# A change to a kernel

A Trainium2 kernel in raw Bass. Each change is traced through the code before it is run; then its result is given, and at the end why.

## The inputs

From the reference program:

~~~python
kernel_name = 'mk_adj_resnorm_d1_adj_r2_5cf552'
_drawn_inputs = setup_inputs
def setup_inputs(seed: int=0):
    np.random.seed(seed)
    _w = jnp.asarray
    def _rec_inputs():
        import jax
        import jax.numpy as jnp
        _gk = jax.random.key(seed)
        x = 7.22e-05 + 1 * jax.random.normal(jax.random.fold_in(_gk, 1), (8, 1024, 512), jnp.float32)
        _a = jax.random.bernoulli(jax.random.fold_in(_gk, 2), 0.00390625, (1024, 1024))
        _a = jnp.logical_or(_a, jnp.eye(1024, dtype=bool))
        _af = _a.astype(jnp.float32)
        adj = _af
        return (x, adj)
    x, adj = _rec_inputs()
    def _L0_gnn_setup():
        import jax, jax.numpy as jnp
        import numpy as np
        EPS = 1e-08
        def _row_stochastic_causal(A, causal_mask):
            A = A * causal_mask
            deg = jnp.maximum(A.sum(axis=-1, keepdims=True), EPS)
            return A / deg
        key = jax.random.key(seed)
        k = jax.random.split(key, 5)
        B, N, D = (4, 1024, 512)
        s = 1.0 / np.sqrt(D)
        h = jax.random.normal(k[0], (B, N, D), dtype=jnp.float32)
        W_lang = jax.random.normal(k[1], (D, D), dtype=jnp.float32) * s
        W_grav = jax.random.normal(k[2], (D, D), dtype=jnp.float32) * s
        W_V = jax.random.normal(k[3], (D, D), dtype=jnp.float32) * s
        W_O = jax.random.normal(k[4], (D, D), dtype=jnp.float32) * s
        causal_mask = jnp.tril(jnp.ones((N, N), dtype=jnp.float32))
        gate_logit = jnp.zeros((), jnp.float32)
        log_sigma = jnp.zeros((), jnp.float32)
        return {'h': h, 'causal_mask': causal_mask, 'W_lang': W_lang, 'W_grav': W_grav, 'W_V': W_V, 'W_O': W_O, 'gate_logit': gate_logit, 'log_sigma': log_sigma}
    _L0_gnn_all = _L0_gnn_setup()
    _L0_gnn_in = {k: v for k, v in _L0_gnn_all.items() if k in ('W_lang', 'W_grav', 'W_V', 'W_O', 'gate_logit', 'log_sigma')}
    del _L0_gnn_all
    return {'x': x, 'adj': adj, 'L0_gnn_W_lang': _L0_gnn_in['W_lang'], 'L0_gnn_W_grav': _L0_gnn_in['W_grav'], 'L0_gnn_W_V': _L0_gnn_in['W_V'], 'L0_gnn_W_O': _L0_gnn_in['W_O'], 'L0_gnn_gate_logit': _L0_gnn_in['gate_logit'], 'L0_gnn_log_sigma': _L0_gnn_in['log_sigma']}
def setup_inputs(seed=0):
    import zlib
    import numpy as np
    out = dict(_drawn_inputs(seed))
    spreads = {}
    factors = {}
    for name, (base, spread) in spreads.items():
        noise = np.random.default_rng([zlib.crc32(name.encode()), seed]).standard_normal(out[name].shape)
        drawn = base * np.exp(spread * noise) if base else spread * noise
        out[name] = jnp.asarray(drawn.astype(out[name].dtype))
    for name, factor in factors.items():
        out[name] = (out[name] * factor).astype(out[name].dtype)
    return out
~~~

## The kernel

This version passes the check below. Parts that the changes do not touch are left out, as marked.

~~~python
from collections import namedtuple
from contextlib import ExitStack
import concourse.bass as bass
from concourse import mybir
P = 128
F32 = mybir.dt.float32
F16 = mybir.dt.float16
U32 = mybir.dt.uint32
ALU = mybir.AluOpType
ACT = mybir.ActivationFunctionType
AX_X = mybir.AxisListType.X
RMAX = bass.bass_isa.ReduceOp.max
EPS = 1e-8
LN_EPS = 1e-5
K_SCALE = 2.0 ** 13
EXPONENT = 0x7F800000
BANK = 512
WARM_UP = 19
HI, LO = 0, 1
Signal = namedtuple("Signal", "sem per_batch before")
def count(signal, b, n):
    assert signal.before + n > 0
    return b * signal.per_batch + (signal.before + n)
def program(nc, x, xT, adj, WlT, WgT, Wv, WoT, gate_logit, log_sigma, y):
    B, N, D = x.shape
    NT = N // P
    DC = D // P
    HALVES = N // BANK
    LAST = B - 1
    DMA = 16
    KEPT = NT // 2
    row_base = [sum(NT - 1 - r for r in range(i)) for i in range(KEPT + 1)]
    DIAG = row_base[KEPT]
    SLOTS = DIAG + NT
    def slot(i, j):
        return DIAG + i if i == j else row_base[i % KEPT] + j - i - 1
    BCAST_G, BCAST_L = 0, HALVES
    V_JOB = 2 * HALVES
    Z_JOB = V_JOB + NT
    Z_JOBS = 2 * DC * HALVES
    PROJ_JOBS = Z_JOB + Z_JOBS
    z_jobs = [(k, c, h) for h in range(HALVES) for k in range(2) for c in range(DC)]
    WVO_JOBS = DC
    of_kind = [[("z", q) for q, job in enumerate(z_jobs) if job[0] == k] for k in range(2)]
    WG_FROM = len(of_kind[0])
    WVO_FROM = WG_FROM + 3
    WVO_END = WVO_FROM + WVO_JOBS
    setup_jobs = of_kind[0] + of_kind[1][:3] + [("wvo", i) for i in range(WVO_JOBS)] + of_kind[1][3:]
    all_d, all_e = slice(0, DC), slice(0, D)
    w_pieces = [(0, all_d, slice(c * P, (c + 1) * P)) for c in range(DC)]
    w_pieces += [(n, slice(c, c + 2), all_e) for n in (1, 2, 3) for c in range(0, DC, 2)]
    w_pieces.append((4, all_d, all_e))
    pieces_after = {5: [4, 5], 6: [6, 7], 7: [8], 8: [9], WVO_END + 2: [10]}
    pieces_of = lambda n: 1 + max(p for p in range(len(w_pieces)) if w_pieces[p][0] == n)
    def jobs(i, more):
        first, last = [(0, NT // 2), (NT // 2, NT), (0, 0), (0, 0)][i] if i < KEPT else (
            (2 * (i - KEPT), 2 * (i - KEPT) + 2) if i < NT else (Z_JOBS // 2, Z_JOBS))
        todo = [("v" if i < KEPT else "z", q) for q in range(first, last) if i < KEPT or more]
        mid = 0 if i < KEPT else 1 if i < NT else 2
        return todo[:mid], todo[mid:]
    def early(i, more):
        return not more and i >= 3
    def ring_index(job):
        return (V_JOB if job[0] == "v" else Z_JOB) + job[1]
    with ExitStack() as ctx:
        def sb(name, shape, dt=F32):
            return ctx.enter_context(nc.sbuf_tensor(name, shape, dt))
        def psum(name, shape):
            return ctx.enter_context(nc.psum_tensor(name, shape, F32))
        def signal(name, per_batch=0, before=0):
            return Signal(ctx.enter_context(nc.semaphore(name)), per_batch, before)
        gram = [psum("gram_l", [P, N]), psum("gram_g", [P, N])]
        proj = psum("proj", [P, 2, BANK])
        kt_ps = psum("kt_ps", [P, BANK])
        out_ps = psum("out_ps", [P, D])
        mask = sb("mask", [P, NT, N])
        wl = sb("wl", [P, 2, DC, D], F16)
        wg = sb("wg", [P, 2, DC, D], F16)
        wvo = sb("wvo", [P, 2, DC, D], F16)
        ident = sb("ident", [P, P])
        xT32 = sb("xT32", [P, DC, N])
        xs = sb("xs", [P, 2, DC, N], F16)
        z = [sb("zl", [P, 2, DC, N], F16), sb("zg", [P, 2, DC, N], F16)]
        vo = sb("vo", [P, 2, NT, D], F16)
        saved = [sb("saved_l", [P, SLOTS, P]), sb("saved_g", [P, SLOTS, P])]
        rn_b = sb("rn_b", [P, N])
        nsq_b = sb("nsq_b", [P, N])
        rmask = sb("rmask", [P, N])
        a_row = sb("a_row", [P, 2, N])
        e_row = sb("e_row", [P, 2, N])
        kt = sb("kt", [P, 2, NT, P], F16)
        xy = sb("xy", [P, 2, D])
        wmax = sb("wmax", [P, 5])
        wtop = sb("wtop", [P, 5])
        wscale = sb("wscale", [P, 5])
        wtmp = sb("wtmp", [P, 6])
        wmax_half = sb("wmax_half", [P, 4, 2])
        gate = sb("gate", [P, 1])
        lsig = sb("lsig", [P, 1])
        gtmp = sb("gtmp", [P, 4])
        fixed = sb("fixed", [P, 4])
        xmax = sb("xmax", [P, DC + 2])
        sx = sb("sx", [P, 4])
        bc = sb("bc", [P, 8])
        sq = sb("sq", [P, 2, NT])
        norm = sb("norm", [P, NT])
        rn = sb("rn", [P, NT])
        nsq = sb("nsq", [P, NT])
        half = sb("half", [P, NT])
        mhalf = sb("mhalf", [P, 1])
        deg = sb("deg", [P, 2, 2])
        dinv = sb("dinv", [P, 2, 2])
        coef = sb("coef", [P, 2, 2])
        stats = sb("stats", [P, 6])
        mv = sb("mv", [P, 2, 2])
        lnp = sb("lnp", [P, 2, 4])
        w_loaded = [[signal(f"w{n}_half{h}_loaded") for h in range(2)] for n in range(4)]
        scalars_loaded = signal("scalars_loaded")
        mask_loaded = signal("mask_loaded")
        first_xT_loaded = [signal(f"first_xT{c}_loaded") for c in range(DC)]
        xT_loaded = signal("xT_loaded", DMA)
        x_loaded = [signal(f"x_loaded{s}", DMA * NT // 2) for s in range(2)]
        y_stored = [signal(f"y_stored{s}", DMA * NT // 2) for s in range(2)]
        gram_ready = [signal("gram_l_ready", NT + 1), signal("gram_g_ready", NT + 1)]
        proj_ready = signal("proj_ready", PROJ_JOBS, WVO_JOBS + Z_JOBS)
        kt_ready = signal("kt_ready", 2 * NT)
        out_ready = signal("out_ready", NT)
        gram_saved = [signal("gram_l_saved", NT), signal("gram_g_saved", NT)]
        w_hi = signal("w_hi")
        scalars_exp = signal("scalars_exp")
        x_hi = signal("x_hi", DC, DC * HALVES)
        proj_hi = signal("proj_hi", NT + Z_JOBS, Z_JOBS)
        exp_done = signal("exp_done", NT)
        e_scaled = signal("e_scaled", NT)
        kt_hi = signal("kt_hi", 2 * NT)
        y_ready = signal("y_ready", NT)
        gram_drained = [signal("gram_l_drained", NT + 1, 1), signal("gram_g_drained", NT + 1, 1)]
        w_part = signal("w_part")
        w_scale_ready = signal("w_scale_ready")
        w_lo = signal("w_lo")
        x_part = signal("x_part", 1, 1)
        x_scale_ready = signal("x_scale_ready", 1, 1)
        x_lo = signal("x_lo", DC, DC * HALVES)
        sq_ready = signal("sq_ready", 1)
        rn_ready = signal("rn_ready", 1)
        nsq_ready = signal("nsq_ready", 1)
        proj_drained = signal("proj_drained", PROJ_JOBS, WVO_JOBS + Z_JOBS)
        coef_g_ready = signal("coef_g_ready", NT)
        k_formed = signal("k_formed", NT)
        kt_drained = signal("kt_drained", 2 * NT, 1)
        out_drained = signal("out_drained", NT, 1)
        mv_ready = signal("mv_ready", NT)
        VEC_SETUP = 20
        VEC_BATCH = 80
        vec_link = signal("vec_link", VEC_BATCH, VEC_SETUP)
        ident_zero = signal("ident_zero")
        ident_ready = signal("ident_ready")
        mask_ready = signal("mask_ready")
        halves_ready = signal("halves_ready")
        w_max_ready = signal("w_max_ready")
        x_max_ready = signal("x_max_ready", 1, 1)
        norm_ready = signal("norm_ready", 1)
        rmask_ready = signal("rmask_ready", NT)
        ln_ready = signal("ln_ready", NT)
        pool_link = signal("pool_link", 2 * NT)
        passed = signal("passed")
        flat = lambda t, a: t[:].rearrange(a)
        z_half = flat(xT32, "p c n -> p (c n)").bitcast(F16).rearrange("p (k c n) -> p k c n", k=2, c=DC)
        w32 = [
            flat(saved[0], "p s q -> p (s q)")[:, 0:DC * D],
            flat(saved[1], "p s q -> p (s q)")[:, 0:DC * D],
            flat(a_row, "p s n -> p (s n)"),
            flat(vo, "p h t d -> p (h t d)").bitcast(F32)[:, 0:DC * D],
        ]
        wvo32 = flat(e_row, "p s n -> p (s n)")
        w32.append(wvo32)
        in_parts = lambda t: t.rearrange("p (h c e) -> p h c e", h=2, c=DC)
        wv_s = in_parts(flat(saved[0], "p s q -> p (s q)").bitcast(F16)[:, 0:2 * DC * D])
        wo_s = in_parts(flat(vo, "p h t d -> p (h t d)")[:, 2 * DC * D:4 * DC * D])
        w_split = [wl, wg, wv_s, wo_s, wvo]
        def split_of(piece, part):
            n, chunks, cols = w_pieces[piece]
            return w_split[n][:, part, chunks, cols]
        def whole_of(piece):
            n, chunks, cols = w_pieces[piece]
            return w32[n].rearrange("p (c e) -> p c e", c=DC)[:, chunks, cols]
        y_rows = y.rearrange("b (t p) d -> b t p d", p=P)
        x_rows = x.rearrange("b (t p) d -> b t p d", p=P)
        xT_rows = xT.rearrange("b (c p) n -> b p c n", p=P)
        x_wait = lambda r: DMA * (r // 2 + 1)
        block = ctx.enter_context(nc.Block())
        def own_bank(b, i):
            return isinstance(b, int) and early(i + 1, b < LAST)
        def kt_bank(b, i, h):
            return proj[:, 0, :] if h == 1 and own_bank(b, i) else kt_ps[:]
        def hold(eng, signal, value):
            eng.wait_ge(signal.sem, value)
            eng.sem_inc(passed.sem, 1)
        @block.sync
        def _(sp):
            for c in range(DC):
                sp.dma_start(xT32[:, c, :], xT_rows[0][:, c, :]).then_inc(first_xT_loaded[c].sem, DMA)
            for n, src in enumerate((WlT, WgT, Wv, WoT)):
                for h in range(2):
                    chunks = slice(h * DC // 2, (h + 1) * DC // 2)
                    sp.dma_start(w32[n].rearrange("p (c e) -> p c e", c=DC)[:, chunks, :],
                                 src.rearrange("(c p) e -> p c e", p=P)[:, chunks, :]).then_inc(w_loaded[n][h].sem, DMA)
            sp.dma_start(gate[:], gate_logit.broadcast_to([P, 1])).then_inc(scalars_loaded.sem, DMA)
            sp.dma_start(lsig[:], log_sigma.broadcast_to([P, 1])).then_inc(scalars_loaded.sem, DMA)
            sp.dma_start(mask[:], adj.rearrange("(t p) m -> p t m", p=P)).then_inc(mask_loaded.sem, DMA)
            def load_x(b, r):
                sp.dma_start(xy[:, r % 2, :], x_rows[b, r]).then_inc(x_loaded[r % 2].sem, DMA)
            def batch(b, more):
                load_x(b, 0)
                load_x(b, 1)
                if more:
                    for k in range(2):
                        sp.wait_ge(gram_ready[k].sem, count(gram_ready[k], b, 1))
                    sp.dma_start(xT32[:], xT_rows[b + 1]).then_inc(xT_loaded.sem, DMA)
                for r in range(NT):
                    sp.wait_ge(y_ready.sem, count(y_ready, b, r + 1))
                    sp.dma_start(y_rows[b, r], xy[:, r % 2, :]).then_inc(y_stored[r % 2].sem, DMA)
                    if r + 2 < NT:
                        sp.wait_ge(y_stored[r % 2].sem, count(y_stored[r % 2], b, x_wait(r)))
                        load_x(b, r + 2)
                for s in range(2):
                    hold(sp, y_stored[s], count(y_stored[s], b, x_wait(NT - 1)))
            with sp.Fori(0, LAST) as b:
                batch(b, True)
            batch(LAST, False)
        @block.tensor
        def _(pe):
            def three_passes(out, left, right, chunks, done, chunk_ready=None):
                passes = [(c, a, b) for c in range(chunks) for a, b in ((HI, HI), (HI, LO), (LO, HI))]
                for n, (c, a, b) in enumerate(passes):
                    if chunk_ready is not None and n % 3 == 0:
                        pe.wait_ge(chunk_ready.sem, c + 1)
                    last = nc.tensor.matmul(out, left(a, c), right(b, c),
                                            start=(n == 0), stop=(n == len(passes) - 1))
                last.then_inc(done.sem, 1)
            def ring_wait(b, n):
                k = count(proj_drained, b, n - 1)
                pe.wait_ge(proj_drained.sem, k)
            def z_job(b, q, n):
                k, c, h = z_jobs[q]
                w = (wl, wg)[k]
                ring_wait(b, n)
                three_passes(proj[:, n % 2, :], lambda a, d: w[:, a, d, c * P:(c + 1) * P],
                             lambda a, d: xs[:, a, d, h * BANK:(h + 1) * BANK], DC, proj_ready)
            def run_jobs(b, todo):
                for job in todo:
                    n = ring_index(job)
                    if job[0] == "v":
                        t = job[1]
                        ring_wait(b, n)
                        three_passes(proj[:, n % 2, :], lambda a, d: xs[:, a, d, t * P:(t + 1) * P],
                                     lambda a, d: wvo[:, a, d, :], DC, proj_ready)
                    else:
                        if job[1] == 0:
                            pe.wait_ge(x_lo.sem, count(x_lo, b, DC))
                        z_job(b, job[1], n)
            def diagonal(b, k):
                pe.wait_ge(gram_drained[k].sem, count(gram_drained[k], b, 0))
                for t in range(NT):
                    if k == 1 and t == NT // 2:
                        pe.wait_ge(proj_drained.sem, count(proj_drained, b, 0))
                    cols = slice(t * P, (t + 1) * P)
                    for c in range(DC):
                        hi = z[k][:, HI, c, cols]
                        nc.tensor.matmul(gram[k][:, cols], hi, z_half[:, k, c, cols], start=(c == 0), stop=False)
                        last = nc.tensor.matmul(gram[k][:, cols], hi, z[k][:, LO, c, cols],
                                                start=False, stop=(c == DC - 1))
                last.then_inc(gram_ready[k].sem, 1)
            def gram_row(b, i, k):
# ... lines 275 to 278 left out
                pieces = [(a, e) for a, e in pieces if a < e]
                for c in range(DC if pieces else 0):
                    for n, (l, r) in enumerate(((HI, HI), (HI, LO), (LO, HI))):
                        for a, e in pieces:
# ... lines 283 to 286 left out
            def spread(b, first, column, ready):
                pe.wait_ge(ready.sem, count(ready, b, 1))
                for h in range(HALVES):
                    ring_wait(b, first + h)
                    for t in range(BANK // P):
                        col = column[:, h * BANK // P + t:h * BANK // P + t + 1]
                        last = nc.tensor.transpose(proj[:, (first + h) % 2, t * P:(t + 1) * P],
                                                   col.broadcast_to([P, P]), ident[:])
                    last.then_inc(proj_ready.sem, 1)
            def turn_k(b, i, h):
                if h == 0:
                    pe.wait_ge(k_formed.sem, count(k_formed, b, i + 1))
                pe.wait_ge(kt_drained.sem, count(kt_drained, b, 2 * i if own_bank(b, i) else 2 * i + h))
                for t in range(NT // 2):
                    j = h * NT // 2 + t
                    last = nc.tensor.transpose(kt_bank(b, i, h)[:, t * P:(t + 1) * P], a_row[:, i % 2, j * P:(j + 1) * P], ident[:])
                last.then_inc(kt_ready.sem, 1)
# ... lines 304 to 323 left out
            for n in range(WVO_JOBS + Z_JOBS):
# ... lines 325 to 333 left out
                if what == "wvo":
                    if i == 0:
                        pe.wait_ge(w_lo.sem, pieces_of(3))
                    three_passes(proj[:, n % 2, :], lambda a, c: wv_s[:, a, c, i * P:(i + 1) * P],
                                 lambda a, c: wo_s[:, a, c, :], DC, proj_ready)
                else:
                    k, c, h = z_jobs[i]
                    w = (wl, wg)[k]
                    three_passes(proj[:, n % 2, :], lambda a, d: w[:, a, d, c * P:(c + 1) * P],
                                 lambda a, d: xs[:, a, d, h * BANK:(h + 1) * BANK], DC, proj_ready,
                                 x_lo if n == 0 else None)
            def batch(b, more):
                pe.wait_ge(proj_drained.sem, count(proj_drained, b, -DC))
                diagonal(b, 1)
                diagonal(b, 0)
                for i in range(NT + 1):
                    before, after = jobs(i, more)
                    if i == 0:
                        spread(b, BCAST_G, nsq, nsq_ready)
                    else:
                        turn_k(b, i - 1, 0)
                    if i < NT and not early(i, more):
                        gram_row(b, i, 1)
                    if i == 0:
                        spread(b, BCAST_L, rn, rn_ready)
                    if i == 0:
                        pe.wait_ge(w_lo.sem, pieces_of(4))
                    run_jobs(b, before)
                    if i > 0:
                        turn_k(b, i - 1, 1)
                    if i < NT:
                        gram_row(b, i, 0)
                    if i + 1 < NT and early(i + 1, more):
                        gram_row(b, i + 1, 1)
                    run_jobs(b, after)
                    if i > 0:
                        out_row(b, i - 1)
# ... lines 371 to 374 left out
        def _(act):
            def split_hi(piece):
                n = w_pieces[piece][0]
                act.wait_ge(w_scale_ready.sem, (1, 2, 2, 2, 3)[n])
                nc.scalar.activation(split_of(piece, HI), whole_of(piece), ACT.Identity,
                                     scale=wscale[:, n:n + 1]).then_inc(w_hi.sem, 1)
            def x_chunk(c, cols=slice(0, N)):
                nc.scalar.activation(xs[:, HI, c, cols], xT32[:, c, cols], ACT.Identity,
                                     scale=sx[:, 0:1]).then_inc(x_hi.sem, 1)
            def z_hi(q, bank):
                k, c, h = z_jobs[q]
                cols = slice(h * BANK, (h + 1) * BANK)
                nc.scalar.mul(z_half[:, k, c, cols], proj[:, bank, :], 0.5)
                nc.scalar.copy(z[k][:, HI, c, cols], proj[:, bank, :]).then_inc(proj_hi.sem, 1)
            act.wait_ge(x_scale_ready.sem, 1)
            for h in range(HALVES):
                for c in range(DC):
                    x_chunk(c, slice(h * BANK, (h + 1) * BANK))
                if h == 0:
                    for piece in range(DC):
                        split_hi(piece)
            for n, (what, i) in enumerate(setup_jobs):
                if what == "z":
                    act.wait_ge(proj_ready.sem, n + 1)
                    if 1 <= n <= DC:
                        act.wait_ge(x_lo.sem, DC + n)
                    z_hi(i, n % 2)
                for piece in pieces_after.get(n, ()):
                    split_hi(piece)
                if n == WVO_FROM:
                    act.wait_ge(scalars_loaded.sem, 2 * DMA)
                    nc.scalar.activation(gtmp[:, 0:1], gate[:], ACT.Exp, scale=-1.0)
                    nc.scalar.activation(gtmp[:, 1:2], lsig[:], ACT.Exp).then_inc(scalars_exp.sem, 1)
            def run_jobs(b, todo):
                for job in todo:
                    n = ring_index(job)
                    act.wait_ge(proj_ready.sem, count(proj_ready, b, n + 1))
                    if job[0] == "v":
                        nc.scalar.copy(vo[:, HI, job[1], :], proj[:, n % 2, :]).then_inc(proj_hi.sem, 1)
                    else:
                        z_hi(job[1], n % 2)
            def save_row(b, i, k):
                act.wait_ge(gram_drained[k].sem, count(gram_drained[k], b, i + 2))
                s = slot(i, i + 1)
                nc.scalar.copy(saved[k][:, s:s + NT - 1 - i, :].rearrange("p s q -> p (s q)"),
                               gram[k][:, (i + 1) * P:]).then_inc(gram_saved[k].sem, 1)
            def turned(b, i, h):
                act.wait_ge(kt_ready.sem, count(kt_ready, b, 2 * i + h + 1))
                nc.scalar.copy(kt[:, HI, h * NT // 2:(h + 1) * NT // 2, :].rearrange("p t q -> p (t q)"),
                               kt_bank(b, i, h)).then_inc(kt_hi.sem, 1)
            def normalise(b, i):
                act.wait_ge(ln_ready.sem, count(ln_ready, b, i + 1))
                s = i % 2
                nc.scalar.activation(xy[:, s, :], xy[:, s, :], ACT.Identity, scale=lnp[:, s, 1:2],
                                     bias=lnp[:, s, 2:3]).then_inc(y_ready.sem, 1)
            def batch(b, more):
                for k in (1, 0):
                    act.wait_ge(gram_drained[k].sem, count(gram_drained[k], b, 1))
                    nc.scalar.copy(saved[k][:, DIAG:DIAG + NT, :].rearrange("p s q -> p (s q)"),
                                   gram[k][:]).then_inc(gram_saved[k].sem, 1)
                for i in range(NT + 1):
                    before, after = jobs(i, more)
                    if i > 0 and not early(i, more):
                        turned(b, i - 1, 0)
                    if more and i in (2, 3):
                        if i == 2:
                            act.wait_ge(x_scale_ready.sem, count(x_scale_ready, b, 1))
                            act.wait_ge(proj_ready.sem, count(proj_ready, b, Z_JOB))
                        x_chunk(2 * i - 4)
                    if early(i, more):
                        turned(b, i - 1, 0)
                        turned(b, i - 1, 1)
                        if i < NT - 1:
                            save_row(b, i, 1)
                    if i < NT:
                        act.wait_ge(gram_drained[1].sem, count(gram_drained[1], b, i + 2))
                        nc.scalar.activation(e_row[:, i % 2, :], e_row[:, i % 2, :], ACT.Exp,
                                             scale=bc[:, 3:4]).then_inc(exp_done.sem, 1)
                    if i < NT - 1 and not early(i, more):
                        save_row(b, i, 1)
                    run_jobs(b, before)
                    if i > 0 and not early(i, more):
                        turned(b, i - 1, 1)
                    if i < NT:
                        act.wait_ge(coef_g_ready.sem, count(coef_g_ready, b, i + 1))
                        nc.scalar.activation(e_row[:, i % 2, :], e_row[:, i % 2, :], ACT.Identity,
                                             scale=coef[:, i % 2, 1:2]).then_inc(e_scaled.sem, 1)
                    if more and i in (2, 3):
                        x_chunk(2 * i - 3)
                    if i == NT and not more:
                        normalise(b, i - 3)
                    if i > 1 and (more or i != NT - 1):
                        normalise(b, i - 2)
                    if i < NT - 1:
                        save_row(b, i, 0)
                    run_jobs(b, after)
                normalise(b, NT - 1)
# ... lines 472 to 475 left out
        def _(dve):
            links = [0]
            def link(ins, base):
                links[0] += 1
                ins.then_inc(vec_link.sem, 1)
                dve.wait_ge(vec_link.sem, base + links[0])
            def scale_from(out, top, tmp, base):
                link(nc.vector.tensor_scalar(tmp, top, 1e-30, None, ALU.max), base)
                link(nc.vector.tensor_scalar(tmp.bitcast(U32), tmp.bitcast(U32), EXPONENT, None, ALU.bitwise_and), base)
                link(nc.vector.reciprocal(tmp, tmp), base)
                return nc.vector.tensor_scalar(out, tmp, 4.0, None, ALU.mult)
            def top_of(out, in_):
                return nc.vector.tensor_reduce(out, in_, AX_X, ALU.max, apply_absolute_value=True)
            def weight_top(n, h):
                dve.wait_ge(w_loaded[n][h].sem, DMA)
                return top_of(wmax_half[:, n, h:h + 1], w32[n][:, h * DC * D // 2:(h + 1) * DC * D // 2])
            def split_lo(piece):
                dve.wait_ge(w_hi.sem, piece + 1)
                n = w_pieces[piece][0]
                nc.vector.scalar_tensor_tensor(split_of(piece, LO), whole_of(piece), wscale[:, n:n + 1],
                                               split_of(piece, HI), ALU.mult, ALU.subtract).then_inc(w_lo.sem, 1)
            def x_chunk(c, value, cols=slice(0, N)):
                dve.wait_ge(x_hi.sem, value)
                nc.vector.scalar_tensor_tensor(xs[:, LO, c, cols], xT32[:, c, cols], sx[:, 0:1], xs[:, HI, c, cols],
                                               ALU.mult, ALU.subtract).then_inc(x_lo.sem, 1)
            def z_lo(q, s):
                k, c, h = z_jobs[q]
                cols = slice(h * BANK, (h + 1) * BANK)
                nc.vector.tensor_tensor(z[k][:, LO, c, cols], proj[:, s, :], z[k][:, HI, c, cols],
                                        ALU.subtract).then_inc(proj_drained.sem, 1)
            for s in (gram_drained[0], gram_drained[1], kt_drained, out_drained):
                dve.sem_inc(s.sem, 1)
            for c in range(DC):
                dve.wait_ge(first_xT_loaded[c].sem, DMA)
                last = top_of(xmax[:, c:c + 1], xT32[:, c, :])
            link(last, 0)
# ... lines 512 to 531 left out
            for n, (what, i) in enumerate(setup_jobs):
                if what == "z":
                    zs += 1
                    dve.wait_ge(proj_hi.sem, zs)
                    z_lo(i, n % 2)
                else:
                    dve.wait_ge(proj_ready.sem, n + 1)
                    nc.vector.tensor_copy(wvo32[:, i * D:(i + 1) * D], proj[:, n % 2, :]).then_inc(proj_drained.sem, 1)
# ... lines 540 to 546 left out
                if n == 4:
                    dve.wait_ge(w_max_ready.sem, 2)
                    scale_from(wscale[:, 1:4], wtop[:, 1:4], wtmp[:, 1:4], 0).then_inc(w_scale_ready.sem, 1)
                for piece in pieces_after.get(n, ()) if n < WVO_FROM else ():
                    split_lo(piece)
                if n == WVO_END - 1:
# ... lines 553 to 572 left out
            dve.wait_ge(w_lo.sem, len(w_pieces))
            dve.wait_ge(ident_ready.sem, 1)
            dve.wait_ge(mask_ready.sem, 1)
            def run_jobs(b, todo):
                for job in todo:
                    n = ring_index(job)
                    dve.wait_ge(proj_hi.sem, count(proj_hi, b, n - V_JOB + 1))
                    if job[0] == "v":
                        t = job[1]
                        nc.vector.tensor_tensor(vo[:, LO, t, :], proj[:, n % 2, :], vo[:, HI, t, :],
                                                ALU.subtract).then_inc(proj_drained.sem, 1)
                    else:
                        z_lo(job[1], n % 2)
            def squares(b, k, done):
                dve.wait_ge(gram_ready[k].sem, count(gram_ready[k], b, 1))
                prod = e_row[:, k, :].rearrange("p (t q) -> p t q", t=NT)
                eye = ident[:].unsqueeze(1).broadcast_to([P, NT, P])
                nc.vector.scalar_tensor_tensor(prod, gram[k][:].rearrange("p (t q) -> p t q", t=NT), 2.0, eye,
                                               ALU.mult, ALU.mult).then_inc(gram_drained[k].sem, 1)
                dve.wait_ge(gram_drained[k].sem, count(gram_drained[k], b, 1))
                last = nc.vector.tensor_reduce(sq[:, k, :], prod, AX_X, ALU.add)
                if done is not None:
                    last.then_inc(done.sem, 1)
                return last
            def whole_diagonal(b, i, k, base):
                dve.wait_ge(gram_ready[k].sem, count(gram_ready[k], b, i + 2))
                tile = gram[k][:, i * P:(i + 1) * P]
                link(nc.vector.tensor_tensor(tile, tile, saved[k][:, slot(i, i), :], ALU.add), base)
            def unspread(b, first, to):
                for h in range(HALVES):
                    n = first + h
                    dve.wait_ge(proj_ready.sem, count(proj_ready, b, n + 1))
                    nc.vector.tensor_copy(to[:, h * BANK:(h + 1) * BANK], proj[:, n % 2, :]).then_inc(proj_drained.sem, 1)
            def turned(b, i, h):
                dve.wait_ge(kt_hi.sem, count(kt_hi, b, 2 * i + h + 1))
                part = lambda s: kt[:, s, h * NT // 2:(h + 1) * NT // 2, :].rearrange("p t q -> p (t q)")
                nc.vector.tensor_tensor(part(LO), kt_bank(b, i, h), part(HI), ALU.subtract).then_inc(kt_drained.sem, 1)
            def residual(b, i):
                s = i % 2
                dve.wait_ge(out_ready.sem, count(out_ready, b, i + 1))
                dve.wait_ge(x_loaded[s].sem, count(x_loaded[s], b, x_wait(i)))
                nc.vector.scalar_tensor_tensor(xy[:, s, :], out_ps[:], bc[:, 4:5], xy[:, s, :],
                                               ALU.mult, ALU.add).then_inc(out_drained.sem, 1)
            def moments(b, i, base):
                s = i % 2
                dve.wait_ge(out_drained.sem, count(out_drained, b, i + 1))
                links[0] += 1
                nc.vector.bn_stats(stats[:], xy[:, s, :]).then_inc(vec_link.sem, 1)
                hold(dve, vec_link, base + links[0])
                nc.vector.bn_aggr(mv[:, s, :], stats[:]).then_inc(mv_ready.sem, 1)
            def batch(b, more):
                base = count(vec_link, b, 0)
                links[0] = 0
                link(squares(b, 1, None), base)
                nc.vector.tensor_scalar(nsq[:], sq[:, 1, :], -0.5, None, ALU.mult).then_inc(nsq_ready.sem, 1)
                nc.vector.tensor_tensor(bc[:, 0:1], sx[:, 0:1], wscale[:, 0:1], ALU.mult)
                nc.vector.tensor_tensor(bc[:, 1:2], sx[:, 0:1], wscale[:, 1:2], ALU.mult)
                link(nc.vector.tensor_tensor(bc[:, 2:3], sx[:, 0:1], fixed[:, 3:4], ALU.mult), base)
                nc.vector.tensor_scalar(bc[:, 5:6], bc[:, 0:1], EPS, None, ALU.mult)
                link(nc.vector.reciprocal(bc[:, 6:8], bc[:, 1:3]), base)
                nc.vector.tensor_scalar(bc[:, 4:5], bc[:, 7:8], 1.0 / K_SCALE, None, ALU.mult)
                nc.vector.tensor_scalar(bc[:, 3:4], bc[:, 6:7], bc[:, 6:7], fixed[:, 2:3],
                                        ALU.mult, ALU.mult)
                dve.wait_ge(nsq_ready.sem, count(nsq_ready, b, 1))
                squares(b, 0, sq_ready)
                unspread(b, BCAST_G, nsq_b)
                dve.wait_ge(norm_ready.sem, count(norm_ready, b, 1))
                link(nc.vector.tensor_scalar(norm[:], norm[:], bc[:, 5:6], None, ALU.max), base)
                nc.vector.reciprocal(rn[:], norm[:]).then_inc(rn_ready.sem, 1)
                dve.wait_ge(rn_ready.sem, count(rn_ready, b, 1))
                dve.wait_ge(proj_drained.sem, count(proj_drained, b, BCAST_G + HALVES))
                for i in range(NT + 1):
                    s = i % 2
                    before, after = jobs(i, more)
                    if more and i == 2:
                        dve.wait_ge(x_max_ready.sem, count(x_max_ready, b, 1))
                        scale_from(sx[:, 0:1], xmax[:, DC + 1:DC + 2], sx[:, 1:2], base).then_inc(x_scale_ready.sem, 1)
                    if i > 0 and not early(i, more):
                        turned(b, i - 1, 0)
                    if i > 1 and not early(i, more):
                        residual(b, i - 2)
                        moments(b, i - 2, base)
                    if i < NT:
                        whole_diagonal(b, i, 1, base)
                        nc.vector.scalar_tensor_tensor(e_row[:, s, :], gram[1][:], nsq[:, i:i + 1], nsq_b[:],
                                                       ALU.add, ALU.add).then_inc(gram_drained[1].sem, 1)
# ... lines 659 to 696 left out
                    if more and i in (0, 1):
                        if i == 0:
                            dve.wait_ge(xT_loaded.sem, count(xT_loaded, b, DMA))
                        part = slice(i * DC // 2, (i + 1) * DC // 2)
                        last = top_of(xmax[:, part], xT32[:, part, :])
# ... lines 702 to 704 left out
                                                    ALU.max).then_inc(x_part.sem, 1)
                    if more and i in (2, 3):
                        x_chunk(2 * i - 3, count(x_hi, b, 2 * i - 2))
                residual(b, NT - 1)
                moments(b, NT - 1, base)
                return links[0]
            with dve.Fori(0, LAST) as b:
                used = batch(b, True)
            assert used == vec_link.per_batch, used
            batch(LAST, False)
        @block.gpsimd
        def _(pool):
            nc.gpsimd.memset(ident[:], 0.0).then_inc(ident_zero.sem, 1)
            nc.gpsimd.memset(half[:], 0.5)
            nc.gpsimd.memset(mhalf[:], -0.5).then_inc(halves_ready.sem, 1)
            pool.wait_ge(ident_zero.sem, 1)
            nc.gpsimd.affine_select(out=ident[:], in_=ident[:], compare_op=ALU.not_equal, fill=1.0, base=0,
                                    pattern=[[-1, P]], channel_multiplier=1).then_inc(ident_ready.sem, 1)
            pool.wait_ge(x_part.sem, 1)
            nc.gpsimd.partition_all_reduce(xmax[:, DC + 1:DC + 2], xmax[:, DC:DC + 1], P, RMAX).then_inc(x_max_ready.sem, 1)
            for n, cols in enumerate((slice(0, 1), slice(1, 4), slice(4, 5))):
                if n == 2:
                    pool.wait_ge(mask_loaded.sem, DMA)
                    for t in range(NT):
                        tile = mask[:, t, t * P:(t + 1) * P]
                        last = nc.gpsimd.affine_select(out=tile, in_=tile, compare_op=ALU.not_equal, fill=0.0, base=0,
                                                       pattern=[[-1, P]], channel_multiplier=1)
                    last.then_inc(mask_ready.sem, 1)
                pool.wait_ge(w_part.sem, n + 1)
                nc.gpsimd.partition_all_reduce(wtop[:, cols], wmax[:, cols], P, RMAX).then_inc(w_max_ready.sem, 1)
            pool.wait_ge(halves_ready.sem, 1)
            pool.wait_ge(mask_ready.sem, 1)
            def masked_norms(b, i):
                if i == 0:
                    pool.wait_ge(proj_drained.sem, count(proj_drained, b, BCAST_L + HALVES))
                pool.wait_ge(gram_drained[0].sem, count(gram_drained[0], b, i + 1))
                nc.gpsimd.tensor_tensor(rmask[:], mask[:, i, :], rn_b[:], ALU.mult).then_inc(rmask_ready.sem, 1)
            def layer_norm(b, i):
                s = i % 2
                hold(pool, mv_ready, count(mv_ready, b, i + 1))
                nc.gpsimd.tensor_scalar(lnp[:, s, 0:1], mv[:, s, 1:2], LN_EPS, 1.0, ALU.add,
                                        ALU.mult).then_inc(pool_link.sem, 1)
                pool.wait_ge(pool_link.sem, count(pool_link, b, 2 * i + 1))
                nc.gpsimd.tensor_tensor(lnp[:, s, 1:2], lnp[:, s, 0:1], mhalf[:], ALU.pow).then_inc(pool_link.sem, 1)
                hold(pool, pool_link, count(pool_link, b, 2 * i + 2))
                nc.gpsimd.tensor_scalar(lnp[:, s, 2:3], mv[:, s, 0:1], lnp[:, s, 1:2], -1.0, ALU.mult,
                                        ALU.mult).then_inc(ln_ready.sem, 1)
            def batch(b, more):
                pool.wait_ge(sq_ready.sem, count(sq_ready, b, 1))
                nc.gpsimd.tensor_tensor(norm[:], sq[:, 0, :], half[:], ALU.pow).then_inc(norm_ready.sem, 1)
                masked_norms(b, 0)
                for i in range(NT + 1):
                    if more and i == 2:
                        hold(pool, x_part, count(x_part, b, 1))
                        nc.gpsimd.partition_all_reduce(xmax[:, DC + 1:DC + 2], xmax[:, DC:DC + 1], P,
                                                       RMAX).then_inc(x_max_ready.sem, 1)
                    if i > 1:
                        layer_norm(b, i - 2)
                    if i + 1 < NT:
                        masked_norms(b, i + 1)
                layer_norm(b, NT - 1)
            with pool.Fori(0, LAST) as b:
                batch(b, True)
            batch(LAST, False)
def kernel(x, adj, L0_gnn_W_lang, L0_gnn_W_grav, L0_gnn_W_V, L0_gnn_W_O, L0_gnn_gate_logit, L0_gnn_log_sigma):
    import numpy as np
    import concourse.bacc as bacc
    from concourse.bass_utils import run_bass_kernel_spmd
    x = np.asarray(x)
    arrays = {
        "x": np.ascontiguousarray(x),
        "xT": np.ascontiguousarray(x.transpose(0, 2, 1)),
        "adj": np.ascontiguousarray(adj),
        "WlT": np.ascontiguousarray(np.asarray(L0_gnn_W_lang).T),
        "WgT": np.ascontiguousarray(np.asarray(L0_gnn_W_grav).T),
        "Wv": np.ascontiguousarray(L0_gnn_W_V),
        "WoT": np.ascontiguousarray(np.asarray(L0_gnn_W_O).T),
# ... lines 782 to 785 left out
    args = [nc.dram_tensor(n, a.shape, mybir.dt.from_np(a.dtype), kind="ExternalInput").ap() for n, a in arrays.items()]
    out = nc.dram_tensor("y", x.shape, F32, kind="ExternalOutput").ap()
    program(nc, *args, out)
    r = run_bass_kernel_spmd(nc, [arrays], core_ids=[0])
    return r.results[0]["y"]
~~~

## The check

Each version is built for the chip and then run in the instruction-level simulator with its race detector on. The run must end, and the outputs must be finite and agree with the reference within bounds. A version can fail by a data race, a semaphore race, a deadlock, NaN or inf, wrong values, a read of memory that it has not written, or a refusal by the build. The simulator fills memory that was never written with NaN and refuses most reads of bytes that still belong to an earlier tile.

## Change 1, to the kernel above

~~~diff
--- before.py
+++ after.py
@@ -60,6 +60,9 @@
         return todo[:mid], todo[mid:]
     def early(i, more):
         return not more and i >= 3
+    def xy_of(i):
+        return 2 if i == NT - 1 else i % 2
+    rows_of = [sum(xy_of(i) == s for i in range(NT)) for s in range(3)]
     def ring_index(job):
         return (V_JOB if job[0] == "v" else Z_JOB) + job[1]
     with ExitStack() as ctx:
@@ -89,7 +92,7 @@
         a_row = sb("a_row", [P, 2, N])
         e_row = sb("e_row", [P, 2, N])
         kt = sb("kt", [P, 2, NT, P], F16)
-        xy = sb("xy", [P, 2, D])
+        xy = sb("xy", [P, 3, D])
         wmax = sb("wmax", [P, 5])
         wtop = sb("wtop", [P, 5])
         wscale = sb("wscale", [P, 5])
@@ -112,15 +115,15 @@
         dinv = sb("dinv", [P, 2, 2])
         coef = sb("coef", [P, 2, 2])
         stats = sb("stats", [P, 6])
-        mv = sb("mv", [P, 2, 2])
-        lnp = sb("lnp", [P, 2, 4])
+        mv = sb("mv", [P, 3, 2])
+        lnp = sb("lnp", [P, 3, 4])
         w_loaded = [[signal(f"w{n}_half{h}_loaded") for h in range(2)] for n in range(4)]
         scalars_loaded = signal("scalars_loaded")
         mask_loaded = signal("mask_loaded")
         first_xT_loaded = [signal(f"first_xT{c}_loaded") for c in range(DC)]
         xT_loaded = signal("xT_loaded", DMA)
-        x_loaded = [signal(f"x_loaded{s}", DMA * NT // 2) for s in range(2)]
-        y_stored = [signal(f"y_stored{s}", DMA * NT // 2) for s in range(2)]
+        x_loaded = [signal(f"x_loaded{s}", DMA * rows_of[s]) for s in range(3)]
+        y_stored = [signal(f"y_stored{s}", DMA * rows_of[s]) for s in range(3)]
         gram_ready = [signal("gram_l_ready", NT + 1), signal("gram_g_ready", NT + 1)]
         proj_ready = signal("proj_ready", PROJ_JOBS, WVO_JOBS + Z_JOBS)
         kt_ready = signal("kt_ready", 2 * NT)
@@ -187,7 +190,7 @@
         y_rows = y.rearrange("b (t p) d -> b t p d", p=P)
         x_rows = x.rearrange("b (t p) d -> b t p d", p=P)
         xT_rows = xT.rearrange("b (c p) n -> b p c n", p=P)
-        x_wait = lambda r: DMA * (r // 2 + 1)
+        x_wait = lambda i: DMA * sum(xy_of(r) == xy_of(i) for r in range(i + 1))
         block = ctx.enter_context(nc.Block())
         def own_bank(b, i):
             return isinstance(b, int) and early(i + 1, b < LAST)
@@ -209,22 +212,23 @@
             sp.dma_start(lsig[:], log_sigma.broadcast_to([P, 1])).then_inc(scalars_loaded.sem, DMA)
             sp.dma_start(mask[:], adj.rearrange("(t p) m -> p t m", p=P)).then_inc(mask_loaded.sem, DMA)
             def load_x(b, r):
-                sp.dma_start(xy[:, r % 2, :], x_rows[b, r]).then_inc(x_loaded[r % 2].sem, DMA)
+                sp.dma_start(xy[:, xy_of(r), :], x_rows[b, r]).then_inc(x_loaded[xy_of(r)].sem, DMA)
             def batch(b, more):
                 load_x(b, 0)
                 load_x(b, 1)
+                load_x(b, NT - 1)
                 if more:
                     for k in range(2):
                         sp.wait_ge(gram_ready[k].sem, count(gram_ready[k], b, 1))
                     sp.dma_start(xT32[:], xT_rows[b + 1]).then_inc(xT_loaded.sem, DMA)
                 for r in range(NT):
                     sp.wait_ge(y_ready.sem, count(y_ready, b, r + 1))
-                    sp.dma_start(y_rows[b, r], xy[:, r % 2, :]).then_inc(y_stored[r % 2].sem, DMA)
-                    if r + 2 < NT:
-                        sp.wait_ge(y_stored[r % 2].sem, count(y_stored[r % 2], b, x_wait(r)))
+                    sp.dma_start(y_rows[b, r], xy[:, xy_of(r), :]).then_inc(y_stored[xy_of(r)].sem, DMA)
+                    if r + 2 < NT - 1:
+                        sp.wait_ge(y_stored[xy_of(r)].sem, count(y_stored[xy_of(r)], b, x_wait(r)))
                         load_x(b, r + 2)
-                for s in range(2):
-                    hold(sp, y_stored[s], count(y_stored[s], b, x_wait(NT - 1)))
+                for r in (NT - 3, NT - 2, NT - 1):
+                    hold(sp, y_stored[xy_of(r)], count(y_stored[xy_of(r)], b, x_wait(r)))
             with sp.Fori(0, LAST) as b:
                 batch(b, True)
             batch(LAST, False)
@@ -424,8 +428,8 @@
                                kt_bank(b, i, h)).then_inc(kt_hi.sem, 1)
             def normalise(b, i):
                 act.wait_ge(ln_ready.sem, count(ln_ready, b, i + 1))
-                s = i % 2
-                nc.scalar.activation(xy[:, s, :], xy[:, s, :], ACT.Identity, scale=lnp[:, s, 1:2],
+                s, xy_row = xy_of(i), xy[:, xy_of(i), :]
+                nc.scalar.activation(xy_row, xy_row, ACT.Identity, scale=lnp[:, s, 1:2],
                                      bias=lnp[:, s, 2:3]).then_inc(y_ready.sem, 1)
             def batch(b, more):
                 for k in (1, 0):
@@ -608,13 +612,13 @@
                 part = lambda s: kt[:, s, h * NT // 2:(h + 1) * NT // 2, :].rearrange("p t q -> p (t q)")
                 nc.vector.tensor_tensor(part(LO), kt_bank(b, i, h), part(HI), ALU.subtract).then_inc(kt_drained.sem, 1)
             def residual(b, i):
-                s = i % 2
+                s = xy_of(i)
                 dve.wait_ge(out_ready.sem, count(out_ready, b, i + 1))
                 dve.wait_ge(x_loaded[s].sem, count(x_loaded[s], b, x_wait(i)))
                 nc.vector.scalar_tensor_tensor(xy[:, s, :], out_ps[:], bc[:, 4:5], xy[:, s, :],
                                                ALU.mult, ALU.add).then_inc(out_drained.sem, 1)
             def moments(b, i, base):
-                s = i % 2
+                s = xy_of(i)
                 dve.wait_ge(out_drained.sem, count(out_drained, b, i + 1))
                 links[0] += 1
                 nc.vector.bn_stats(stats[:], xy[:, s, :]).then_inc(vec_link.sem, 1)
@@ -740,7 +744,7 @@
                 pool.wait_ge(gram_drained[0].sem, count(gram_drained[0], b, i + 1))
                 nc.gpsimd.tensor_tensor(rmask[:], mask[:, i, :], rn_b[:], ALU.mult).then_inc(rmask_ready.sem, 1)
             def layer_norm(b, i):
-                s = i % 2
+                s = xy_of(i)
                 hold(pool, mv_ready, count(mv_ready, b, i + 1))
                 nc.gpsimd.tensor_scalar(lnp[:, s, 0:1], mv[:, s, 1:2], LN_EPS, 1.0, ALU.add,
                                         ALU.mult).then_inc(pool_link.sem, 1)
~~~

### Trace

1. Hunks in order, with NT = 8.
- `xy_of`, `rows_of`: row 7 maps to slot 2, the other rows to i % 2; `rows_of` = [4, 3, 1].
- `xy`: third slot, [P, 3, 512] fp32. `mv` and `lnp`: third slot.
- `x_loaded`, `y_stored`: three semaphores each, per-batch totals 64, 48 and 16.
- `x_wait`: a count of rows so far in the same slot.
- Sync queue: row 7 is loaded at batch start, the reload condition becomes `r + 2 < NT - 1`, and three holds end the batch.
- `normalise`, `residual`, `moments`, `layer_norm`: index by `xy_of(i)`.

2. Counts. `x_wait` gives 16, 32, 48, 64 for rows 0, 2, 4, 6; 16, 32, 48 for rows 1, 3, 5; and 16 for row 7. The last value in each slot equals the per-batch total, so `b * signal.per_batch + (signal.before + n)` is exact in every batch: row 7 of batch 2 waits for 2*16 + 16 = 48. The assertion in `count` sees only positive values.

3. Which rows are loaded? The batch opens with 0, 1 and 7. In the loop, r = 0 loads 2, r = 1 loads 3, and so on to r = 4, which loads 6. At r = 5 the sum is 7, not below 7, so nothing is loaded. Each row is loaded once and x_loaded receives 4, 3 and 1 increments of 16, matching step 2.

4. Can a load overwrite a slot still being stored? For r = 0 to 4, the line `sp.wait_ge(y_stored[xy_of(r)].sem, ...)` waits for the full count of that store before reloading the slot. At the end, stores 5, 6 and 7 may be in flight together, but on three different semaphores. The holds require y_stored[1] at 48, y_stored[0] at 64 and y_stored[2] at 16 per batch. All precede the next batch's loads of rows 0, 1 and 7 on the same sequencer. The Trainium skill's DMA page says completion is not FIFO and only the full increment means landed; these waits rely only on full increments.

5. Do two loads share a semaphore in flight? Row 2 is issued after row 0 was stored, which needs y_ready for row 0, which follows the vector wait on x_loaded[0]. Row 7 of batch b+1 similarly follows store 7 of batch b. So no wait on x_loaded can be met by a later load.

6. The early load also removes an edge. Formerly residual(7) waited for a load that followed store 5, hence normalise(5). Did anything else need that edge? The slot-1 users in `residual`, `moments`, `layer_norm` and `normalise` were `xy`, `mv` and `lnp`, and row 7 now uses slot 2 in all three.
- `residual(7)` reads and writes xy[:, 2], loaded under x_loaded[2].
- `moments(7)` writes mv[:, 2]; only `layer_norm(7)` reads it, after mv_ready.
- `layer_norm(7)` writes lnp[:, 2, 0:3]; `normalise(7)` reads columns 1 and 2, after ln_ready.
No half of row 7 still touches slot 1 of these three, so row 5's data is safe.

7. Reuse of slot 2 over batches: bn_aggr for row 7 of b+1 must follow the Pool reads of mv[:, 2] in batch b. The chain is Pool's last `tensor_scalar` → ln_ready → normalise(7) → y_ready → store 7 → hold → load → x_loaded[2] → residual(7) → moments(7). The same chain puts the new lnp write behind the old ScalarE read. Slots 0 and 1 keep theirs: row 0 follows the hold on row 6, row 1 the hold on row 5.

8. `stats` remains single. moments(7) follows moments(6) on VectorE, with bn_aggr(6) reading what bn_stats(7) overwrites. For other neighbours, the x_loaded edge of row i+1 reaches only row i-1, so the lost edge never separated bn_aggr(6) from bn_stats(7). The fresh read of stats keeps its `hold(dve, vec_link, base + links[0])`, and `links[0]` still rises once per row, so the assertion on 80 is untouched.

9. Did the lost edge protect the next batch's shared buffers? `e_row` and `coef` reads by ScalarE are signalled through exp_done and e_scaled, `xs` through x_hi, and PSUM through the proj, kt and gram signals. normalise(5) reads only `xy` and `lnp`. Part of the vector batch (lines 659 to 696) is left out; the printed users of those two buffers are all converted.

10. Could the waits form a circle? In the last batch normalise(5) is skipped at i = 7 and issued at i = 8, before rows 6 and 7. y_ready therefore still rises in row order. residual(6) needs load 6, which needs store 4, whose normalise runs at i = 6. residual(7) needs only a load issued at batch start. The load of row 7 ahead of the gram_ready waits blocks nothing, since DMA issue has only the finished holds before it.

11. Run-ahead: ln_ready may now reach 8 before ScalarE passes its wait for 6. All its increments come from one Pool stream, in row order, and waits are `wait_ge`; y_ready is likewise from ScalarE alone. A larger value only means later rows are also done, so no wait passes too soon.

12. Space in bytes per partition.
- mask 32768; three weights 24576; ident 512; xT32 16384; xs 16384; z 32768; vo 16384.
- saved: SLOTS = 22 + 8 = 30, giving 2*15360 = 30720.
- rn_b, nsq_b, rmask 12288; a_row and e_row 16384; kt 4096; xy 6144.
These total 209408. Small tensors add 568, giving 209976. The Trainium skill's SBUF page gives about 208 KiB usable, leaving about 2,900. Padding each of 24 small tensors to 64 bytes still fits. Two added semaphores leave about 65, below the 256 on the core, of which some are reserved.

13. Legality: `xy_row` is a [P, 512] fp32 SBUF slice as before, and the [P, 1] scalars stay in SBUF from partition 0. mv[:, 2] and lnp[:, 2] are inside the enlarged shapes and written before being read (step 6).

14. Weighing: no step leaves a fault. The riskiest new access is the early DMA into xy[:, 2] in batch b+1, closed by `hold(sp, y_stored[xy_of(r)], count(y_stored[xy_of(r)], b, x_wait(r)))` for r = NT - 1. The remaining doubt is the unprinted vector lines and allocator padding. The forecast is a pass.

Verdict before the run: it passes the check (chance of passing: 90 in 100).

### Result

The version passed the check.

## Why change 1 passed

A near version failed with a data race:

~~~text
RaceCondition: Single-core race (core 0)
WRITE(mv) without proper synchronization with prior op READ(mv) which is Pool instruction #306, but this WRITE is only synchronized with Pool instructions through #305.
Prior Instruction I-4732 :  PL TensorScalarPtr out=[dt.float32@lnp_set+4:[[8, 128], [1, 1]]] in=[dt.float32@mv_set+3:[[4, 128], [1, 1]], 0.00001, 1] op0=AluOpType.add reverse0=False op1=AluOpType.mult reverse1=False apply_transpose=False is_tensor_scalar_addr=False is_scalar_tensor_tensor=False is_tensor_tensor_scan=False negate_second_output=False  update:S[pool_link]++1
[cut]
~~~

From that version to this one:

~~~diff
--- before.py
+++ after.py
@@ -116,6 +116,6 @@
         coef = sb("coef", [P, 2, 2])
         stats = sb("stats", [P, 6])
-        mv = sb("mv", [P, 2, 2])
-        lnp = sb("lnp", [P, 2, 4])
+        mv = sb("mv", [P, 3, 2])
+        lnp = sb("lnp", [P, 3, 4])
         w_loaded = [[signal(f"w{n}_half{h}_loaded") for h in range(2)] for n in range(4)]
         scalars_loaded = signal("scalars_loaded")
@@ -429,5 +429,5 @@
             def normalise(b, i):
                 act.wait_ge(ln_ready.sem, count(ln_ready, b, i + 1))
-                s, xy_row = i % 2, xy[:, xy_of(i), :]
+                s, xy_row = xy_of(i), xy[:, xy_of(i), :]
                 nc.scalar.activation(xy_row, xy_row, ACT.Identity, scale=lnp[:, s, 1:2],
                                      bias=lnp[:, s, 2:3]).then_inc(y_ready.sem, 1)
@@ -619,8 +619,8 @@
                                                ALU.mult, ALU.add).then_inc(out_drained.sem, 1)
             def moments(b, i, base):
-                s = i % 2
+                s = xy_of(i)
                 dve.wait_ge(out_drained.sem, count(out_drained, b, i + 1))
                 links[0] += 1
-                nc.vector.bn_stats(stats[:], xy[:, xy_of(i), :]).then_inc(vec_link.sem, 1)
+                nc.vector.bn_stats(stats[:], xy[:, s, :]).then_inc(vec_link.sem, 1)
                 hold(dve, vec_link, base + links[0])
                 nc.vector.bn_aggr(mv[:, s, :], stats[:]).then_inc(mv_ready.sem, 1)
@@ -745,5 +745,5 @@
                 nc.gpsimd.tensor_tensor(rmask[:], mask[:, i, :], rn_b[:], ALU.mult).then_inc(rmask_ready.sem, 1)
             def layer_norm(b, i):
-                s = i % 2
+                s = xy_of(i)
                 hold(pool, mv_ready, count(mv_ready, b, i + 1))
                 nc.gpsimd.tensor_scalar(lnp[:, s, 0:1], mv[:, s, 1:2], LN_EPS, 1.0, ALU.add,
~~~

The change loads row 7 at batch start, so `residual(7)` no longer waits for a load that followed store 5, and with it `normalise(5)` and the Pool reads of row 5. In the last batch nothing printed replaces that edge: at `i == NT`, ScalarE issues `turned(b, i - 1, 0)` and `turned(b, i - 1, 1)` before `normalise(b, i - 3)`. In looped batches `normalise(5)` runs one trip before `turned(7, 0)`, so the order survives.

The near version kept `s = i % 2` for `mv` and `lnp`, so rows 5 and 7 shared slot 1. Its message names a READ at `mv_set+3`, which is slot 1, column 1, with output `lnp_set+4`: the first `tensor_scalar` of `layer_norm` on an odd row, likely row 5. The unnamed WRITE is likely the `bn_aggr` of row 7, ordered only through Pool #305. `lnp` had the same exposure; no run shows that race.

Here `mv = sb("mv", [P, 3, 2])`, `lnp` with three slots, and `s = xy_of(i)` give row 7 bytes of its own. Across batches, slot 2 is reused only behind `hold(sp, y_stored[xy_of(r)], ...)`. The rule, from the message, is that a write must be synchronised with earlier reads of the same bytes on another engine.

The trace in hindsight. The forecast was right. Step 6 decided it: it names the edge lost with the early load and shows that `xy`, `mv` and `lnp` all move row 7 to slot 2. Step 7 closes the reuse across batches.

The recount agrees: slot totals 64, 48 and 16; 30 saved slots; 209408 + 568 = 209976 bytes, leaving about 2,900 of about 208 KiB; 24 small tensors; 65 semaphores.

Step 9 rests partly on left-out vector lines, as it says, and step 12 on a guess at padding. The result settles both doubts for the simulator and the build; it settles nothing about the chip.

To carry over. When a load is moved earlier into a new buffer slot, list every other small buffer indexed by the same row parity that relied on the old load's wait, and check each for a write ordered behind the earlier row's reads, including in a last batch whose order differs.
